# A change to a kernel

A Trainium2 kernel in raw Bass. Each change is traced through the code before it is run; then its result is given, and at the end why.

## The inputs

From the reference program:

~~~python
kernel_name = 'mk_xattn_seq_d1_seqx_r2_a89edc'
_drawn_inputs = setup_inputs
def setup_inputs(seed: int=0):
    np.random.seed(seed)
    _w = jnp.asarray
    def _rec_inputs():
        import jax
        import jax.numpy as jnp
        _rk = jax.random.key(seed)
        x = -0.0003929 + 0.9999 * jax.random.normal(jax.random.fold_in(_rk, 1), (16, 512, 512), jnp.float32)
        _lenS = 512 - jax.random.randint(jax.random.fold_in(_rk, 7), (16,), 0, max(1, 512 // 4) + 1, jnp.int32)
        _lenS2 = 512 - jax.random.randint(jax.random.fold_in(_rk, 8), (16,), 0, max(1, 512 // 4) + 1, jnp.int32)
        _ctx_1024P = jax.random.normal(jax.random.fold_in(_rk, 11), (16, 16, 512), jnp.float32)
        _ctx_1024c = jax.random.dirichlet(jax.random.fold_in(_rk, 511), 0.3 * jnp.ones((16,), jnp.float32), (16, 512))
        _ctx_1024t = jnp.einsum('bsk,bkd->bsd', _ctx_1024c, _ctx_1024P)
        _ctx_1024t = _ctx_1024t * jax.lax.rsqrt(jnp.mean(jnp.square(_ctx_1024t)) + 1e-12) * 0.953939
        ctx_1024 = 0.000227908 + 0.99994 * (_ctx_1024t + 0.3 * jax.random.normal(jax.random.fold_in(_rk, 611), (16, 512, 512), jnp.float32))
        itok_BxS_0_255 = jax.random.randint(jax.random.fold_in(_rk, 12), (16, 512), 0, 128, jnp.int32)
        return (x, ctx_1024, itok_BxS_0_255)
    x, ctx_1024, itok_BxS_0_255 = _rec_inputs()
    def _L0_xattn_setup():
        import jax, jax.numpy as jnp
        import numpy as np
        import math
        EPS_RMS = 1.1920929e-07
        EPS_DEN = 1e-06
        def rmsnorm(x, gamma):
            ms = jnp.mean(x * x, axis=-1, keepdims=True)
            return x * jax.lax.rsqrt(ms + EPS_RMS) * gamma
        key = jax.random.key(seed)
        ks = jax.random.split(key, 8)
        B, T, K, D = (4, 2048, 128, 512)
        x_tokens = jax.random.normal(ks[0], (B, T, D), dtype=jnp.float32)
        ctx = jax.random.normal(ks[1], (B, K, D), dtype=jnp.float32)
        idx = jnp.sort(jax.random.randint(ks[2], (B, T), 0, K), axis=-1)
        s = 1.0 / math.sqrt(D)
        Wq = jax.random.normal(ks[3], (D, D), dtype=jnp.float32) * s
        Wk = jax.random.normal(ks[4], (D, D), dtype=jnp.float32) * s
        Wv = jax.random.normal(ks[5], (D, D), dtype=jnp.float32) * s
        Wo = jax.random.normal(ks[6], (D, D), dtype=jnp.float32) * s
        return {'x_tokens': x_tokens, 'ctx': ctx, 'ctx_index_per_token': idx, 'gamma_q': jnp.ones((D,), jnp.float32), 'gamma_kv': jnp.ones((D,), jnp.float32), 'Wq': Wq, 'Wk': Wk, 'Wv': Wv, 'Wo': Wo}
    _L0_xattn_all = _L0_xattn_setup()
    _L0_xattn_in = {k: v for k, v in _L0_xattn_all.items() if k in ('gamma_q', 'gamma_kv', 'Wq', 'Wk', 'Wv', 'Wo')}
    del _L0_xattn_all
    return {'x': x, 'ctx_1024': ctx_1024, 'itok_BxS_0_255': itok_BxS_0_255, 'L0_xattn_gamma_q': _L0_xattn_in['gamma_q'], 'L0_xattn_gamma_kv': _L0_xattn_in['gamma_kv'], 'L0_xattn_Wq': _L0_xattn_in['Wq'], 'L0_xattn_Wk': _L0_xattn_in['Wk'], 'L0_xattn_Wv': _L0_xattn_in['Wv'], 'L0_xattn_Wo': _L0_xattn_in['Wo']}
def setup_inputs(seed=0):
    import zlib
    import numpy as np
    out = dict(_drawn_inputs(seed))
    spreads = {'L0_xattn_gamma_q': (1.0, 0.2), 'L0_xattn_gamma_kv': (1.0, 0.2)}
    factors = {}
    for name, (base, spread) in spreads.items():
        noise = np.random.default_rng([zlib.crc32(name.encode()), seed]).standard_normal(out[name].shape)
        drawn = base * np.exp(spread * noise) if base else spread * noise
        out[name] = jnp.asarray(drawn.astype(out[name].dtype))
    for name, factor in factors.items():
        out[name] = (out[name] * factor).astype(out[name].dtype)
    return out
~~~

## The kernel

This version passes the check below. Parts that the changes do not touch are left out, as marked.

~~~python
from contextlib import ExitStack
import concourse.bass as bass
from concourse import mybir
F32 = mybir.dt.float32
F32R = mybir.dt.float32r
BF16 = mybir.dt.bfloat16
I32 = mybir.dt.int32
ALU = mybir.AluOpType
ACT = mybir.ActivationFunctionType
AX = mybir.AxisListType
EPS_RMS = 1.1920929e-07
EPS_DEN = 1e-06
B, S, D, NK, NH = 16, 512, 512, 512, 16
P = 128
HD = D // NH
C = D // P
G = C
KT = NK // P
KF = P + 2
GUARD = EPS_DEN * HD
WQ, WK, WV, WO = range(4)
HI, LO = 0, 1
TERMS = ((HI, HI), (LO, HI), (HI, LO))
def xattn_program(nc, xT, cT, c128T, idx, gq, gkv, wqT, wkT, wvT, woT, outT):
# ... lines 25 to 28 left out
    with ExitStack() as ctx:
        def sb(name, shape, dt=F32, where=ctx):
            return where.enter_context(nc.sbuf_tensor(name, shape, dt))
# ... lines 32 to 36 left out
        ones = sb("ones", [P, P])
# ... lines 38 to 67 left out
        x_in = sb("x_in", [P, 2, S])
        x_hi = sb("x_hi", [P, C, S], F32R)
        x_lo = sb("x_lo", [P, C, S], F32R)
        x_sq = sb("x_sq", [P, S])
# ... lines 72 to 84 stand in the diff
        v128 = sb("v128", [P, G, B])
        weights = stage[:].rearrange("p a (b v) s -> p (a b) v s", v=2)
# ... lines 87 to 93 stand in the diff
        r = sb("r", [P, 2, S])
        on_hi_n = sb("on_hi_n", [P, C, S], F32R)
        on_lo_n = sb("on_lo_n", [P, C, S], F32R)
        res = sb("res", [P, 2, S])
        ps = ctx.enter_context(nc.psum_tensor("ps", [P, 8, 512], F32))
        w_part = (w_hi, w_lo)
# ... lines 100 to 113 left out
        x_loaded, res_loaded, stored, keys_moved = (two(n) for n in
                                                    ("x_loaded", "res_loaded", "stored", "keys_moved"))
        ctx_loaded, idx_loaded_n = one("ctx_loaded idx_loaded_n")
        s_done, av_done, last_key_done, q_done, k_done, v_done, o_done, ss_done, guard_done, v128_done = one(
            "s_done av_done last_key_done q_done k_done v_done o_done ss_done guard_done v128_done")
        m_ready, e1_ready, o_ready, acc_ready, den_step, r_ready, guard_ready, last_key_built = one(
            "m_ready e1_ready o_ready acc_ready den_step r_ready guard_ready last_key_built")
        rms_step, mask_step, k_lo_ready, q_lo_ready, out_ready, v128_ready = one(
            "rms_step mask_step k_lo_ready q_lo_ready out_ready v128_ready")
        w_ready, x_hi_ready, x_sq_ready, csq_ready, root_ready, kn_hi_ready, k_hi_ready = one(
            "w_ready x_hi_ready x_sq_ready csq_ready root_ready kn_hi_ready k_hi_ready")
        q_hi_ready, v_ready, on_hi_ready = one("q_hi_ready v_ready on_hi_ready")
        settled_count, x_lo_ready, x_sum_step, e_ready, on_ready, on_lo_ready, zeroed = one(
            "settled_count x_lo_ready x_sum_step e_ready on_ready on_lo_ready zeroed")
        CHUNK_TERMS = [(c, pw, pm) for c in range(C) for pw, pm in TERMS]
        def project(out, w, g, moving_hi, moving_lo):
            moving = (moving_hi, moving_lo)
            for n, (c, part_w, part_m) in enumerate(CHUNK_TERMS):
# ... lines 132 to 147 stand in the diff
            sp.wait_ge(k_lo_ready, c * 2 + half + 1)
            settled(sp)
            for u in range(2):
                for quad in range(4):
                    j = 2 * u + quad % 2
                    sp.dma_start(
                        keys[HD * quad:HD * (quad + 1), :].rearrange("p (g j) l k -> p g j l k", j=4)
                        [:, 2 * half:2 * half + 2, j].bitcast(F32),
# ... lines 156 to 238 stand in the diff
            if not (isinstance(b, int) and b == 0 and s == 0):
                pe.wait_ge(m_ready, b * 8 + 2 * s + u - 1)
            if u == 0:
                pe.wait_ge(q_lo_ready, b * 4 + s + 1)
                pe.wait_ge(keys_moved[s // 2], b * 128 + 128)
            for v in range(2):
                for part in (HI, LO):
                    last = nc.tensor.matmul(ps[:, 2 * u + v], keys[:, 4 * s + 2 * u + v, part, 0:P],
                                            queries[:, 2 * s + u], start=part == HI, stop=part == LO)
            last.then_inc(s_done, 1)
        def sums(pe, b, g):
# ... lines 250 to 260 left out
            for j in range(4):
                last = nc.tensor.matmul(ps[HD * j:HD * (j + 1), DEN], den_rows[:, g],
                                        weights[:, (2 * g + j // 2) % 4, j % 2],
                                        start=g == 0, stop=g == G - 1)
            last.then_inc(av_done, 1)
        def last_key_scores(pe, b, s):
            pe.wait_ge(last_key_built, b * 2 + s // 2 + 1)
# ... lines 268 to 390 stand in the diff
            if u == 0 and s == 0:
                dve.wait_ge(mask_step, b * 4 + 4)
            if not (isinstance(b, int) and b == 0 and s < 2):
                dve.wait_ge(av_done, b * 4 + s - 1)
            nc.vector.scalar_tensor_tensor(
                out=weights[:, (2 * s + u) % 4], in0=ps[:, 2 * u:2 * u + 2], scalar=0.0,
                in1=mask[:, par].unsqueeze(1).broadcast_to([P, 2, S]),
                op0=ALU.max, op1=ALU.mult).then_inc(m_ready, 1)
        def masked_last_key(dve, b, par, s):
            dve.wait_ge(last_key_done, b * 4 + s + 1)
# ... lines 401 to 407 stand in the diff
            dve.wait_ge(e_ready, b * 4 + g + 1)
            first = isinstance(b, int) and b == 0
            if not first:
                dve.wait_ge(on_ready, b * 4 + g - 3)
            nc.vector.scalar_tensor_tensor(
                out=o[:, g], in0=e[:, g % 2], scalar=v128[:, g, bass.ds(b, 1)], in1=ps[:, AV],
                op0=ALU.mult, op1=ALU.add).then_inc(o_ready, 1)
            if g == 0:
                if not first:
                    dve.wait_ge(r_ready, b * 4)
                nc.vector.tensor_scalar(den[:], e[:, g % 2], den_sel[:, HD * g:HD * g + 1], None, ALU.mult)\
                    .then_inc(acc_ready, 1)
            else:
                dve.wait_ge(acc_ready, b * 4 + g)
# ... lines 422 to 432 stand in the diff
            if g == 0:
                dve.wait_ge(den_step, b * 3 + 3)
            if not (isinstance(b, int) and b == 0 and g < 2):
# ... lines 436 to 447 stand in the diff
                dve.wait_ge(last_key_done, c * 4 + 2 * half - 2)
            for u in range(2):
                for part in (HI, LO):
                    src = (keys[:, 8 * half:8 * half + 8, part, P:P + 1]
# ... lines 452 to 455 left out
                    last = nc.vector.tensor_copy(dst, src.bitcast(F32))
            last.then_inc(last_key_built, 1)
        def rms_sum(dve, k, n):
            dve.wait_ge(csq_ready, k + 1)
            if not (isinstance(k, int) and k == 0):
# ... lines 461 to 470 stand in the diff
            nc.vector.tensor_tensor(rms_t[:, 0:n], rms_r[:, 0:n], rms_r[:, 0:n], ALU.mult).then_inc(rms_step, 1)
            dve.wait_ge(rms_step, k * 8 + 4)
            nc.vector.scalar_tensor_tensor(out=rms_t[:, 0:n], in0=rms_t[:, 0:n], scalar=-0.5, in1=rms_a[:, 0:n],
                                           op0=ALU.mult, op1=ALU.mult).then_inc(rms_step, 1)
            dve.wait_ge(rms_step, k * 8 + 5)
            nc.vector.scalar_tensor_tensor(out=rms_t[:, 0:n], in0=rms_t[:, 0:n], scalar=1.5, in1=rms_r[:, 0:n],
                                           op0=ALU.add, op1=ALU.mult).then_inc(rms_step, 1)
            dve.wait_ge(rms_step, k * 8 + 6)
# ... lines 479 to 484 stand in the diff
        def keys_low(dve, c, half):
# ... lines 486 to 498 stand in the diff
            dve.wait_ge(idx_loaded_n, c * 16 + 16)
            if not (isinstance(c, int) and c == 0):
                dve.wait_ge(m_ready, c * 8 - 4)
                dve.wait_ge(e1_ready, c * 4 - 2 + 2 * n)
            nc.vector.tensor_scalar(out, idx_in[:], high, None, ALU.is_le).then_inc(mask_step, 1)
            dve.wait_ge(mask_step, c * 4 + 2 * n + 1)
            nc.vector.scalar_tensor_tensor(out=out, in0=idx_in[:], scalar=low, in1=out,
                                           op0=ALU.is_ge, op1=ALU.mult).then_inc(mask_step, 1)
        def make_mask_keys(dve, c, par):
# ... lines 508 to 595 stand in the diff
            nc.scalar.activation(w, w, ACT.Square).then_inc(w_ready, 1)
        def x_high(act, c, k):
            act.wait_ge(x_loaded[k % 2], c * 32 + 16 * (k // 2) + 16)
            if k == 0 and not (isinstance(c, int) and c == 0):
                act.wait_ge(q_done, c * 4)
            nc.scalar.activation(x_hi[:, k], x_in[:, k % 2], ACT.Copy).then_inc(x_hi_ready, 1)
        def x_square(act, c, k):
            if k == 0:
                if not (isinstance(c, int) and c == 0):
                    act.wait_ge(guard_done, c)
            elif k > 1:
                act.wait_ge(x_sum_step, c * 3 + k - 1)
            elif not (isinstance(c, int) and c == 0):
                act.wait_ge(x_sum_step, c * 3)
            nc.scalar.activation(x_sum[:] if k == 0 else x_sq[:], x_in[:, k % 2], ACT.Square)\
                .then_inc(x_sq_ready, 1)
        def ctx_square(act, k, n):
# ... lines 613 to 618 stand in the diff
            nc.scalar.activation(rms_y[:, 0:n], rms_a[:, 0:n], ACT.Sqrt).then_inc(root_ready, 1)
        def kn_high(act, k, n):
            act.wait_ge(rms_step, k * 8 + 7)
# ... lines 622 to 626 left out
            nc.scalar.activation(kn_hi[:, :, 0:n], ctx_in[:, :, 0:n], ACT.Copy).then_inc(kn_hi_ready, 1)
        def keys_high(act, c, half):
            act.wait_ge(k_done, c * 2 + half + 1)
# ... lines 630 to 690 stand in the diff
            kn_high(act, 0, B)
            for k in range(C):
                x_high(act, 0, k)
                x_square(act, 0, k)
# ... lines 695 to 706 stand in the diff
        def x_low(pool, c, k):
            pool.wait_ge(x_hi_ready, c * 4 + k + 1)
            nc.gpsimd.tensor_tensor(x_lo[:, k], x_in[:, k % 2], x_hi[:, k].bitcast(F32), ALU.subtract)\
                .then_inc(x_lo_ready, 1)
        def add_square(pool, c, k):
            pool.wait_ge(x_sq_ready, c * 4 + k + 1)
            if k > 1:
                pool.wait_ge(x_sum_step, c * 3 + k - 1)
            nc.gpsimd.tensor_tensor(x_sum[:], x_sum[:], x_sq[:], ALU.add).then_inc(x_sum_step, 1)
        def square_last_key(pool, b, s):
            pool.wait_ge(e1_ready, b * 4 + s + 1)
            nc.gpsimd.tensor_tensor(e[:, s % 2], e[:, s % 2], e[:, s % 2], ALU.mult).then_inc(e_ready, 1)
        def normalize(pool, b, g):
            pool.wait_ge(r_ready, b * 4 + g + 1)
            pool.wait_ge(o_ready, b * 4 + g + 1)
            nc.gpsimd.tensor_tensor(r[:, g % 2], o[:, g], r[:, g % 2], ALU.mult).then_inc(on_ready, 1)
        def output_low(pool, b, g):
# ... lines 724 to 746 stand in the diff
            nc.gpsimd.memset(keys[:].bitcast(F32), 0.0).then_inc(zeroed, 1)
            nc.gpsimd.memset(last_key[:].bitcast(F32), 0.0).then_inc(zeroed, 1)
            for k in range(C):
                x_low(pool, 0, k)
# ... lines 751 to 759 stand in the diff
                     + [f"{n}{t}" for t in range(KT) for n in ("below", "mask")]
                     + [n for g in range(G) for n in [f"m{g}{t}" for t in range(KT)]
                        + [f"den{g}", f"inv{g}", f"on{g}", f"on_lo{g}"]]
# ... lines 763 to 1048 left out
~~~

## The check

Each version is built for the chip and then run in the instruction-level simulator with its race detector on. The run must end, and the outputs must be finite and agree with the reference within bounds. A version can fail by a data race, a semaphore race, a deadlock, NaN or inf, wrong values, a read of memory that it has not written, or a refusal by the build. The simulator fills memory that was never written with NaN and refuses most reads of bytes that still belong to an earlier tile. The race detector takes semaphore waits and drains, with what follows from them, as order. Queue order serves between TensorE's matmuls and transposes, except in the row-tile case below; on another engine it does not order a compute instruction's write after an earlier compute instruction's read, whatever the distance. It also counts as data races, when nothing orders them, two engines on one PSUM bank and 32-partition quadrant, reads included; two matmuls from different row tiles of one tiling mode into one bank and quadrant; and two Pool instructions in which different Q7 cores both read or both write the same 16 partitions, the cores being counted from each operand's start partition. A wait on an engine's compute instruction covers its earlier compute instructions. Most reads of SBUF or PSUM bytes last written under another tensor's name are refused, padding included.

## Change 1, to the kernel above

~~~diff
--- before.py
+++ after.py
@@ -72,13 +72,13 @@
         x_sum = sb("x_sum", [P, S])
         queries = sb("queries", [P, 2 * G, S], F32R)
         ctx_in = sb("ctx_in", [P, C, KF])
-        csq = sb("csq", [P, C, KF])
         csum = sb("csum", [P, KF])
         rms_a, rms_r, rms_t = (sb(f"rms_{n}", [P, KF]) for n in "art")
         rms_y = csum
         kn_hi = sb("kn_hi", [P, C, KF], F32R)
         kn_lo = sb("kn_lo", [P, C, KF], F32R)
         k_parts = sb("k_parts", [P, G, 2, KF], F32R)
+        csq = k_parts[:, :, 0].bitcast(F32)
         keys = sb("keys", [P, NH, 2, KF], F32R)
         last_key = sb("last_key", [P, 2 * G, 2, P], F32R)
         values = sb("values", [P, D])
@@ -87,7 +87,7 @@
         idx_in = sb("idx_in", [P, S], I32)
         mask = sb("mask", [P, 2, S], BF16)
         mask_last = sb("mask_last", [P, S], BF16)
-        guard = sb("guard", [P, S])
+        guard = sb("guard", [P, 2, S])
         e = sb("e", [P, 2, S])
         o = sb("o", [P, G, S])
         den = sb("den", [P, S])
@@ -132,16 +132,21 @@
                 last = nc.tensor.matmul(out, w_part[part_w][:, w, c, g * P:(g + 1) * P], moving[part_m][:, c],
                                         start=n == 0, stop=n == len(CHUNK_TERMS) - 1)
             return last
-        BANK = (6, 7)
+        Q_BANK, K_BANK, O_BANK, LAST_KEY_BANK = (6, 7, 6, 6), (6, 7), (6, 7, 6, 7), (6, 6, 7, 7)
+        V_BANK, RMS_BANK, GUARD_BANK, V128_BANK = 7, 7, 6, 6
         AV, DEN = 4, 5
         def batches(eng, step):
-            step(eng, 0, 0, False, True)
-            step(eng, 1, 1, True, True)
+            step(eng, 0, 0)
+            step(eng, 1, 1)
             with eng.Fori(0, (B - 4) // 2) as k:
-                step(eng, k * 2 + 2, 0, True, True)
-                step(eng, k * 2 + 3, 1, True, True)
-            step(eng, B - 2, 0, True, True)
-            step(eng, B - 1, 1, True, False)
+                step(eng, k * 2 + 2, 0)
+                step(eng, k * 2 + 3, 1)
+            step(eng, B - 2, 0)
+            step(eng, B - 1, 1)
+        def has_before(b, n):
+            return not isinstance(b, int) or b - n >= 0
+        def has_after(b, n):
+            return not isinstance(b, int) or b + n < B
         def settled(eng):
             eng.sem_inc(settled_count, 1)
         def move_keys(sp, c, half):
@@ -156,83 +161,90 @@
                         k_parts[HD * j:HD * (j + 1), 2 * half:2 * half + 2].bitcast(F32)).then_inc(keys_moved[half], 16)
         def load_x(sp, c, k):
             sp.dma_start(x_in[:, k % 2], x_dram[bass.ds(c, 1), :, k].squeeze(0)).then_inc(x_loaded[k % 2], 16)
-        def load_ctx_idx(sp, c):
+        def load_ctx(sp, c):
             sp.dma_start(ctx_in[:], c_dram[bass.ds(c, 1), :, :, 0:KF].squeeze(0)).then_inc(ctx_loaded, 16)
+        def load_idx(sp, c):
             sp.dma_start(idx_in[:], idx[bass.ds(c, 1)].partition_broadcast(P).squeeze(1))\
                 .then_inc(idx_loaded_n, 16)
         def load_residual(sp, b, g):
-            if g >= 2:
-                sp.wait_ge(stored[g % 2], b * 32 + 16)
+            if g >= 2 or has_before(b, 1):
+                sp.wait_ge(stored[g % 2], b * 32 + 16 * (g // 2))
                 settled(sp)
             sp.dma_start(res[:, g % 2], x_dram[bass.ds(b, 1), :, g].squeeze(0)).then_inc(res_loaded[g % 2], 16)
         def store_output(sp, b, g):
             sp.wait_ge(out_ready, b * 4 + g + 1)
             settled(sp)
             sp.dma_start(out_dram[bass.ds(b, 1), :, g].squeeze(0), res[:, g % 2]).then_inc(stored[g % 2], 16)
-        def sync_step(sp, b, par, has_prev, has_next):
+        def load_x_when_free(sp, c, k, n):
+            sp.wait_ge(x_lo_ready, n + 1)
+            settled(sp)
+            sp.wait_ge(x_sq_ready, n + 1)
+            settled(sp)
+            load_x(sp, c, k)
+        def store_and_load_residuals(sp, b):
+            for g in range(2):
+                store_output(sp, b, g)
+                load_residual(sp, b, g + 2)
+        def sync_step(sp, b, par):
             c = b + 1
-            if has_next:
-                sp.wait_ge(rms_step, c * 8 + 8)
+            if has_after(b, 1):
+                for k in range(2, 4):
+                    load_x_when_free(sp, c, k, c * 4 + k - 2)
+            if has_before(b, 2):
+                for g in range(2, 4):
+                    store_output(sp, b - 2, g)
+            if has_before(b, 1):
+                for g in range(2):
+                    load_residual(sp, b - 1, g)
+            if has_after(b, 2):
+                for k in range(2):
+                    load_x_when_free(sp, c + 1, k, c * 4 + k + 2)
+                sp.wait_ge(rms_step, c * 8 + 16)
                 settled(sp)
-                sp.wait_ge(mask_step, c * 4)
-                settled(sp)
-                load_ctx_idx(sp, c)
-                for k in range(2):
-                    sp.wait_ge(x_lo_ready, b * 4 + k + 3)
-                    settled(sp)
-                    sp.wait_ge(x_sq_ready, b * 4 + k + 3)
-                    settled(sp)
-                    load_x(sp, c, k)
-            if has_prev:
-                load_residual(sp, b - 1, 0)
-                load_residual(sp, b - 1, 1)
-            if has_next:
-                for k in range(2, 4):
-                    sp.wait_ge(x_lo_ready, c * 4 + k - 1)
-                    settled(sp)
-                    sp.wait_ge(x_sq_ready, c * 4 + k - 1)
-                    settled(sp)
-                    load_x(sp, c, k)
+                load_ctx(sp, c + 1)
+            if has_after(b, 1):
                 sp.wait_ge(s_done, b * 8 + 4)
                 settled(sp)
                 sp.wait_ge(last_key_built, b * 2 + 1)
                 settled(sp)
                 move_keys(sp, c, 0)
-            if has_prev:
-                for g in range(4):
-                    store_output(sp, b - 1, g)
-                    if g < 2:
-                        load_residual(sp, b - 1, g + 2)
-            if has_next:
                 sp.wait_ge(s_done, b * 8 + 8)
                 settled(sp)
                 sp.wait_ge(last_key_built, b * 2 + 2)
                 settled(sp)
                 move_keys(sp, c, 1)
-            if has_prev:
-                for i in range(2):
-                    sp.wait_ge(stored[i], b * 32)
-                    settled(sp)
+            if has_after(b, 2):
+                sp.wait_ge(mask_step, c * 4 + 4)
+                settled(sp)
+                load_idx(sp, c + 1)
+            if has_before(b, 1):
+                store_and_load_residuals(sp, b - 1)
         def narrow_sync(sp):
             sp.dma_start(ctx_in[:, :, 0:B], c128T.rearrange("(c p) b -> p c b", p=P)).then_inc(ctx_loaded, 16)
             for k in range(2):
                 load_x(sp, 0, k)
+            load_idx(sp, 0)
             sp.wait_ge(rms_step, 8)
-            load_ctx_idx(sp, 0)
+            load_ctx(sp, 0)
             for k in range(2, 4):
-                sp.wait_ge(x_lo_ready, k - 1)
-                sp.wait_ge(x_sq_ready, k - 1)
-                load_x(sp, 0, k)
+                load_x_when_free(sp, 0, k, k - 2)
+            for k in range(2):
+                load_x_when_free(sp, 1, k, k + 2)
+            sp.wait_ge(rms_step, 16)
+            load_ctx(sp, 1)
             sp.wait_ge(zeroed, 2)
             for half in range(2):
                 move_keys(sp, 0, half)
+            sp.wait_ge(mask_step, 4)
+            load_idx(sp, 1)
             batches(sp, sync_step)
+            for g in range(2, 4):
+                store_output(sp, B - 2, g)
             for g in range(2):
                 load_residual(sp, B - 1, g)
-            for g in range(4):
+            store_and_load_residuals(sp, B - 1)
+            for g in range(2, 4):
                 store_output(sp, B - 1, g)
-                if g < 2:
-                    load_residual(sp, B - 1, g + 2)
             for i in range(2):
                 sp.wait_ge(stored[i], 32 * B)
         def scores(pe, b, s, u):
@@ -268,123 +280,132 @@
             n = 0
             for u in range(2):
                 for part in (HI, LO):
-                    last = nc.tensor.matmul(ps[:, BANK[int(s > 0)]], last_key[:, 2 * s + u, part],
+                    last = nc.tensor.matmul(ps[:, LAST_KEY_BANK[s]], last_key[:, 2 * s + u, part],
                                             queries[:, 2 * s + u], start=n == 0, stop=n == 3)
                     n += 1
             last.then_inc(last_key_done, 1)
-        def pe_queries(pe, c, g, bank):
+        def pe_queries(pe, c, g):
             if g == 0:
                 pe.wait_ge(x_lo_ready, c * 4 + 4)
-            project(ps[:, BANK[bank]], WQ, g, x_hi, x_lo).then_inc(q_done, 1)
-        def pe_keys(pe, c, half, bank):
+            project(ps[:, Q_BANK[g]], WQ, g, x_hi, x_lo).then_inc(q_done, 1)
+        def pe_keys(pe, c, half):
             for gi in range(2):
-                last = project(ps[:, BANK[bank], 256 * gi:256 * gi + KF], WK, 2 * half + gi, kn_hi, kn_lo)
+                last = project(ps[:, K_BANK[half], 256 * gi:256 * gi + KF], WK, 2 * half + gi, kn_hi, kn_lo)
             last.then_inc(k_done, 1)
-        def pe_output(pe, b, g, bank):
-            project(ps[:, BANK[bank]], WO, g, on_hi_n, on_lo_n).then_inc(o_done, 1)
-        def pe_rms(pe, k, n, bank):
+        def pe_values(pe):
+            for n, (ch, part_w, part_k) in enumerate(CHUNK_TERMS):
+                last = nc.tensor.matmul(ps[:, V_BANK], (kn_hi, kn_lo)[part_k][:, ch, 0:P],
+                                        w_part[part_w][:, WV, ch], start=n == 0, stop=n == len(CHUNK_TERMS) - 1)
+            last.then_inc(v_done, 1)
+        def pe_output(pe, b, g):
+            project(ps[:, O_BANK[g]], WO, g, on_hi_n, on_lo_n).then_inc(o_done, 1)
+        def pe_rms(pe, k, n):
             pe.wait_ge(rms_step, k * 8 + 1)
-            nc.tensor.matmul(ps[:, BANK[bank], 0:n], ones[:], csum[:, 0:n], start=True, stop=True)\
+            nc.tensor.matmul(ps[:, RMS_BANK, 0:n], ones[:], csum[:, 0:n], start=True, stop=True)\
                 .then_inc(ss_done, 1)
-        def pe_step(pe, b, par, has_prev, has_next):
+        def pe_guard(pe, c):
+            pe.wait_ge(x_sum_step, c * 3 + 3)
+            nc.tensor.matmul(ps[:, GUARD_BANK], ones[:], x_sum[:], start=True, stop=True).then_inc(guard_done, 1)
+        def pe_step(pe, b, par):
             c = b + 1
             scores(pe, b, 0, 0)
             scores(pe, b, 0, 1)
+            if has_before(b, 1):
+                sums(pe, b - 1, 3)
             pe.wait_ge(q_lo_ready, b * 4 + 4)
-            pe.wait_ge(x_sum_step, b * 3 + 3)
-            nc.tensor.matmul(ps[:, BANK[1]], ones[:], x_sum[:], start=True, stop=True).then_inc(guard_done, 1)
-            if has_prev:
-                sums(pe, b - 1, 3)
             last_key_scores(pe, b, 0)
-            pe.wait_ge(e1_ready, b * 4 + 1)
-            for n, (ch, part_w, part_k) in enumerate(CHUNK_TERMS):
-                last = nc.tensor.matmul(ps[:, BANK[0]], (kn_hi, kn_lo)[part_k][:, ch, 0:P],
-                                        w_part[part_w][:, WV, ch], start=n == 0, stop=n == len(CHUNK_TERMS) - 1)
-            last.then_inc(v_done, 1)
+            if has_before(b, 2):
+                pe.wait_ge(out_ready, b * 4 - 6)
+            elif has_before(b, 1):
+                pe.wait_ge(e1_ready, b * 4)
+            pe_values(pe)
+            if has_before(b, 2):
+                pe.wait_ge(e1_ready, b * 4 + 1)
+                pe_output(pe, b - 2, 2)
+                pe.wait_ge(v_ready, b + 1)
+                pe_output(pe, b - 2, 3)
             scores(pe, b, 1, 0)
             scores(pe, b, 1, 1)
             sums(pe, b, 0)
-            pe.wait_ge(guard_ready, b + 1)
+            if has_before(b, 2):
+                pe.wait_ge(out_ready, b * 4 - 5)
+            else:
+                pe.wait_ge(e1_ready, b * 4 + 1)
             last_key_scores(pe, b, 1)
-            if has_next:
-                pe.wait_ge(v_ready, b + 1)
-                pe_rms(pe, c + 1, KF, 0)
+            if has_before(b, 2):
+                pe.wait_ge(out_ready, b * 4 - 4)
+            if has_after(b, 1):
+                pe_rms(pe, c + 1, KF)
                 pe.wait_ge(e1_ready, b * 4 + 2)
-                pe_queries(pe, c, 0, 1)
+                pe_queries(pe, c, 0)
                 pe.wait_ge(rms_step, c * 8 + 10)
-                pe_queries(pe, c, 1, 0)
+                pe_queries(pe, c, 1)
+                pe.wait_ge(q_lo_ready, c * 4 + 1)
+                pe_guard(pe, c)
             scores(pe, b, 2, 0)
             scores(pe, b, 2, 1)
             sums(pe, b, 1)
-            if has_next:
-                pe.wait_ge(q_lo_ready, c * 4 + 1)
-            else:
-                pe.wait_ge(e1_ready, b * 4 + 2)
+            if has_after(b, 1):
+                pe.wait_ge(q_lo_ready, c * 4 + 2)
             last_key_scores(pe, b, 2)
-            if has_next:
-                pe.wait_ge(q_lo_ready, c * 4 + 2)
+            if has_after(b, 1):
+                pe.wait_ge(guard_ready, c + 1)
                 pe.wait_ge(rms_step, c * 8 + 16)
-                pe_keys(pe, c, 0, 0)
+                pe_keys(pe, c, 0)
                 pe.wait_ge(e1_ready, b * 4 + 3)
-                pe_keys(pe, c, 1, 1)
+                pe_keys(pe, c, 1)
                 pe.wait_ge(k_lo_ready, c * 2 + 1)
-                pe_queries(pe, c, 2, 0)
-            if has_prev:
-                pe.wait_ge(on_lo_ready, b * 4)
-                if has_next:
-                    pe.wait_ge(k_lo_ready, c * 2 + 2)
-                else:
-                    pe.wait_ge(e1_ready, b * 4 + 3)
-                pe_output(pe, b - 1, 0, 1)
-                if has_next:
-                    pe.wait_ge(q_lo_ready, c * 4 + 3)
-                else:
-                    pe.wait_ge(v_ready, b + 1)
-                pe_output(pe, b - 1, 1, 0)
+                pe_queries(pe, c, 2)
             scores(pe, b, 3, 0)
             scores(pe, b, 3, 1)
             sums(pe, b, 2)
-            if has_prev:
-                pe.wait_ge(out_ready, b * 4 - 3)
+            if has_after(b, 1):
+                pe.wait_ge(k_lo_ready, c * 2 + 2)
             else:
-                pe.wait_ge(k_lo_ready, c * 2 + 2)
+                pe.wait_ge(e1_ready, b * 4 + 3)
             last_key_scores(pe, b, 3)
-            if has_prev:
-                pe.wait_ge(out_ready, b * 4 - 2)
-                pe_output(pe, b - 1, 2, 0)
+            if has_before(b, 1):
+                pe.wait_ge(on_lo_ready, b * 4)
+                if has_after(b, 1):
+                    pe.wait_ge(q_lo_ready, c * 4 + 3)
+                pe_output(pe, b - 1, 0)
                 pe.wait_ge(e1_ready, b * 4 + 4)
-                pe_output(pe, b - 1, 3, 1)
-            if has_next:
-                if has_prev:
-                    pe.wait_ge(out_ready, b * 4 - 1)
+                pe_output(pe, b - 1, 1)
+            if has_after(b, 1):
+                if has_before(b, 1):
+                    pe.wait_ge(out_ready, b * 4 - 3)
                 else:
                     pe.wait_ge(q_lo_ready, c * 4 + 3)
-                pe_queries(pe, c, 3, 0)
+                pe_queries(pe, c, 3)
         def narrow_pe(pe):
-            pe_rms(pe, 0, B, 0)
+            pe_rms(pe, 0, B)
             pe.wait_ge(rms_step, 8)
             for g in range(G):
-                last = project(ps[:, BANK[1], B * g:B * (g + 1)], WV, g, kn_hi[:, :, 0:B], kn_lo[:, :, 0:B])
+                last = project(ps[:, V128_BANK, B * g:B * (g + 1)], WV, g, kn_hi[:, :, 0:B], kn_lo[:, :, 0:B])
             last.then_inc(v128_done, 1)
-            pe_rms(pe, 1, KF, 0)
+            pe_rms(pe, 1, KF)
             pe.wait_ge(v128_ready, 1)
-            pe_queries(pe, 0, 0, 1)
+            pe_queries(pe, 0, 0)
             pe.wait_ge(rms_step, 10)
-            pe_queries(pe, 0, 1, 0)
+            pe_queries(pe, 0, 1)
+            pe.wait_ge(q_lo_ready, 1)
+            pe_guard(pe, 0)
             pe.wait_ge(rms_step, 16)
+            pe.wait_ge(guard_ready, 1)
+            pe_keys(pe, 0, 0)
             pe.wait_ge(q_lo_ready, 2)
-            pe_keys(pe, 0, 0, 0)
-            pe_keys(pe, 0, 1, 1)
+            pe_keys(pe, 0, 1)
             pe.wait_ge(k_lo_ready, 1)
-            pe_queries(pe, 0, 2, 0)
+            pe_queries(pe, 0, 2)
             pe.wait_ge(q_lo_ready, 3)
-            pe_queries(pe, 0, 3, 0)
+            pe_queries(pe, 0, 3)
             batches(pe, pe_step)
             sums(pe, B - 1, 3)
-            pe.wait_ge(on_lo_ready, 4 * B)
-            for g in range(G):
-                pe.wait_ge(out_ready, 4 * B - 4 + max(g - 1, 0))
-                pe_output(pe, B - 1, g, 1 - g % 2)
+            for b, g in ((B - 2, 2), (B - 2, 3), (B - 1, 0), (B - 1, 1), (B - 1, 2), (B - 1, 3)):
+                if b == B - 1 and g == 0:
+                    pe.wait_ge(on_lo_ready, 4 * B)
+                pe.wait_ge(out_ready, b * 4 + g - 1)
+                pe_output(pe, b, g)
         def masked_scores(dve, b, par, s, u):
             n = b * 8 + 2 * s + u
             dve.wait_ge(s_done, n + 1)
@@ -401,7 +422,7 @@
             if not (isinstance(b, int) and b == 0 and s < 2):
                 dve.wait_ge(acc_ready, b * 4 + s - 1)
             nc.vector.scalar_tensor_tensor(
-                out=e[:, s % 2], in0=ps[:, BANK[int(s > 0)]], scalar=0.0, in1=mask_last[:],
+                out=e[:, s % 2], in0=ps[:, LAST_KEY_BANK[s]], scalar=0.0, in1=mask_last[:],
                 op0=ALU.max, op1=ALU.mult).then_inc(e1_ready, 1)
         def add_last_key(dve, b, g):
             dve.wait_ge(av_done, b * 4 + g + 1)
@@ -422,11 +443,12 @@
                 nc.vector.scalar_tensor_tensor(
                     out=den[:], in0=e[:, g % 2], scalar=den_sel[:, HD * g:HD * g + 1], in1=den[:],
                     op0=ALU.mult, op1=ALU.add).then_inc(acc_ready, 1)
-        def denominators(dve, b):
+        def denominators(dve, b, par):
             dve.wait_ge(acc_ready, b * 4 + 4)
             nc.vector.tensor_tensor(den[:], ps[:, DEN], den[:], ALU.add).then_inc(den_step, 1)
             dve.wait_ge(den_step, b * 3 + 1)
-            nc.vector.tensor_tensor(den[:], den[:], guard[:], ALU.max).then_inc(den_step, 1)
+            nc.vector.tensor_tensor(den[:], den[:], guard[:, par], ALU.max).then_inc(den_step, 1)
+        def invert_denominators(dve, b):
             dve.wait_ge(den_step, b * 3 + 2)
             nc.vector.reciprocal(den[:], den[:]).then_inc(den_step, 1)
         def spread(dve, b, g):
@@ -436,12 +458,12 @@
                 dve.wait_ge(on_lo_ready, b * 4 + g - 1)
             settled(dve)
             nc.vector.stream_shuffle(r[:, g % 2], den[:], [8 * g] * HD).then_inc(r_ready, 1)
-        def dve_guard(dve, b):
-            dve.wait_ge(guard_done, b + 1)
-            if not (isinstance(b, int) and b == 0):
-                dve.wait_ge(den_step, b * 3 - 1)
-            nc.vector.tensor_scalar(guard[:], ps[:, BANK[1]], GUARD / D, GUARD * EPS_RMS, ALU.mult, ALU.add)\
-                .then_inc(guard_ready, 1)
+        def dve_guard(dve, c, par):
+            dve.wait_ge(guard_done, c + 1)
+            if has_before(c, 2):
+                dve.wait_ge(den_step, c * 3 - 4)
+            nc.vector.tensor_scalar(guard[:, par], ps[:, GUARD_BANK], GUARD / D, GUARD * EPS_RMS,
+                                    ALU.mult, ALU.add).then_inc(guard_ready, 1)
         def build_last_key(dve, c, half):
             dve.wait_ge(keys_moved[half], c * 128 + 128)
             if not (isinstance(c, int) and c == 0):
@@ -461,10 +483,11 @@
                 dve.wait_ge(rms_step, k * 8)
             nc.vector.tensor_reduce(csum[:, 0:n], csq[:, :, 0:n].rearrange("p c k -> p k c"),
                                     axis=AX.X, op=ALU.add).then_inc(rms_step, 1)
+        def rms_mean(dve, k, n):
+            dve.wait_ge(ss_done, k + 1)
+            nc.vector.tensor_scalar(rms_a[:, 0:n], ps[:, RMS_BANK, 0:n], 1.0 / D, EPS_RMS, ALU.mult, ALU.add)\
+                .then_inc(rms_step, 1)
         def rms_scale(dve, k, n):
-            dve.wait_ge(ss_done, k + 1)
-            nc.vector.tensor_scalar(rms_a[:, 0:n], ps[:, BANK[0], 0:n], 1.0 / D, EPS_RMS, ALU.mult, ALU.add)\
-                .then_inc(rms_step, 1)
             dve.wait_ge(root_ready, k + 1)
             nc.vector.reciprocal(rms_r[:, 0:n], rms_y[:, 0:n]).then_inc(rms_step, 1)
             dve.wait_ge(rms_step, k * 8 + 3)
@@ -479,6 +502,7 @@
             nc.vector.tensor_tensor(ctx_in[:, :, 0:n], ctx_in[:, :, 0:n],
                                     rms_t[:, 0:n].unsqueeze(1).broadcast_to([P, C, n]), ALU.mult)\
                 .then_inc(rms_step, 1)
+        def kn_low(dve, k, n):
             dve.wait_ge(kn_hi_ready, k + 1)
             nc.vector.tensor_tensor(kn_lo[:, :, 0:n], ctx_in[:, :, 0:n], kn_hi[:, :, 0:n].bitcast(F32),
                                     ALU.subtract).then_inc(rms_step, 1)
@@ -486,13 +510,13 @@
             dve.wait_ge(k_hi_ready, c * 2 + half + 1)
             nc.vector.tensor_tensor(
                 k_parts[:, 2 * half:2 * half + 2, LO],
-                ps[:, BANK[half]].rearrange("p (g k) -> p g k", g=2)[:, :, 0:KF],
+                ps[:, K_BANK[half]].rearrange("p (g k) -> p g k", g=2)[:, :, 0:KF],
                 k_parts[:, 2 * half:2 * half + 2, HI].bitcast(F32), ALU.subtract).then_inc(k_lo_ready, 1)
-        def queries_low(dve, c, g, bank):
+        def queries_low(dve, c, g):
             dve.wait_ge(q_hi_ready, c * 4 + g + 1)
             for u in range(2):
                 at, to = slice(64 * u, 64 * u + 64), slice(64 - 64 * u, 128 - 64 * u)
-                last = nc.vector.tensor_tensor(queries[to, 2 * g + u], ps[at, BANK[bank]],
+                last = nc.vector.tensor_tensor(queries[to, 2 * g + u], ps[at, Q_BANK[g]],
                                                queries[at, 2 * g + u].bitcast(F32), ALU.subtract)
             last.then_inc(q_lo_ready, 1)
         def make_mask(dve, c, out, n, low, high):
@@ -508,88 +532,104 @@
             make_mask(dve, c, mask[:, par], 0, low_high[:, 0, 0:1], low_high[:, 1, 0:1])
         def make_mask_last(dve, c):
             make_mask(dve, c, mask_last[:], 1, float(P - 1), float(P + 1))
-        def add_residual(dve, b, g, bank):
+        def add_residual(dve, b, g):
             dve.wait_ge(o_done, b * 4 + g + 1)
             dve.wait_ge(res_loaded[g % 2], b * 32 + 16 * (g // 2) + 16)
-            nc.vector.tensor_tensor(res[:, g % 2], ps[:, BANK[bank]], res[:, g % 2], ALU.add).then_inc(out_ready, 1)
-        def dve_step(dve, b, par, has_prev, has_next):
+            nc.vector.tensor_tensor(res[:, g % 2], ps[:, O_BANK[g]], res[:, g % 2], ALU.add).then_inc(out_ready, 1)
+        def dve_step(dve, b, par):
             c = b + 1
             masked_scores(dve, b, par, 0, 0)
+            queries_low(dve, b, 3)
             masked_scores(dve, b, par, 0, 1)
-            if has_prev:
+            if has_before(b, 1):
                 add_last_key(dve, b - 1, 3)
-                denominators(dve, b - 1)
-            dve_guard(dve, b)
             masked_last_key(dve, b, par, 0)
+            if has_before(b, 1):
+                denominators(dve, b - 1, 1 - par)
+            if has_after(b, 1):
+                rms_sum(dve, c + 1, KF)
             build_last_key(dve, b, 1)
-            if has_next:
-                rms_sum(dve, c + 1, KF)
+            if has_before(b, 1):
+                invert_denominators(dve, b - 1)
+            if has_before(b, 2):
+                add_residual(dve, b - 2, 2)
+                add_residual(dve, b - 2, 3)
             masked_scores(dve, b, par, 1, 0)
             masked_scores(dve, b, par, 1, 1)
+            add_last_key(dve, b, 0)
             masked_last_key(dve, b, par, 1)
-            if has_next:
+            if has_after(b, 1):
+                rms_mean(dve, c + 1, KF)
+            if has_before(b, 1):
+                spread(dve, b - 1, 0)
+            if has_after(b, 1):
                 rms_scale(dve, c + 1, KF)
-            if has_prev:
-                spread(dve, b - 1, 0)
+            if has_before(b, 1):
                 spread(dve, b - 1, 1)
-            if has_next:
-                queries_low(dve, c, 0, 1)
-                queries_low(dve, c, 1, 0)
-            if has_prev:
+            if has_after(b, 1):
+                kn_low(dve, c + 1, KF)
+                queries_low(dve, c, 0)
+                queries_low(dve, c, 1)
+                dve_guard(dve, c, 1 - par)
+            masked_scores(dve, b, par, 2, 0)
+            masked_scores(dve, b, par, 2, 1)
+            if has_before(b, 1):
                 spread(dve, b - 1, 2)
                 spread(dve, b - 1, 3)
-            add_last_key(dve, b, 0)
-            masked_scores(dve, b, par, 2, 0)
-            masked_scores(dve, b, par, 2, 1)
+            add_last_key(dve, b, 1)
             masked_last_key(dve, b, par, 2)
-            add_last_key(dve, b, 1)
-            if has_next:
+            if has_after(b, 1):
                 keys_low(dve, c, 0)
+                make_mask_keys(dve, c, 1 - par)
                 keys_low(dve, c, 1)
-                queries_low(dve, c, 2, 0)
-                make_mask_keys(dve, c, 1 - par)
-            if has_prev:
-                add_residual(dve, b - 1, 0, 1)
-                add_residual(dve, b - 1, 1, 0)
+                queries_low(dve, c, 2)
             masked_scores(dve, b, par, 3, 0)
             masked_scores(dve, b, par, 3, 1)
+            add_last_key(dve, b, 2)
             masked_last_key(dve, b, par, 3)
-            add_last_key(dve, b, 2)
-            if has_prev:
-                add_residual(dve, b - 1, 2, 0)
-                add_residual(dve, b - 1, 3, 1)
-            if has_next:
+            if has_after(b, 1):
                 make_mask_last(dve, c)
-                queries_low(dve, c, 3, 0)
                 build_last_key(dve, c, 0)
+            if has_before(b, 1):
+                add_residual(dve, b - 1, 0)
+                add_residual(dve, b - 1, 1)
         def narrow_dve(dve):
             dve.wait_ge(wlo_ready, 4)
             rms_sum(dve, 0, B)
+            rms_mean(dve, 0, B)
             rms_scale(dve, 0, B)
+            kn_low(dve, 0, B)
             dve.wait_ge(v128_done, 1)
-            nc.vector.tensor_copy(v128[:], ps[:, BANK[1], 0:G * B].rearrange("p (g b) -> p g b", g=G))\
+            nc.vector.tensor_copy(v128[:], ps[:, V128_BANK, 0:G * B].rearrange("p (g b) -> p g b", g=G))\
                 .then_inc(v128_ready, 1)
             dve.wait_ge(v128_ready, 1)
             dve.wait_ge(low_high_ready, 1)
             dve.wait_ge(den_sel_ready, 1)
             rms_sum(dve, 1, KF)
+            rms_mean(dve, 1, KF)
             rms_scale(dve, 1, KF)
+            kn_low(dve, 1, KF)
             make_mask_keys(dve, 0, 0)
             make_mask_last(dve, 0)
-            queries_low(dve, 0, 0, 1)
-            queries_low(dve, 0, 1, 0)
+            queries_low(dve, 0, 0)
+            queries_low(dve, 0, 1)
+            dve_guard(dve, 0, 0)
             keys_low(dve, 0, 0)
             keys_low(dve, 0, 1)
-            queries_low(dve, 0, 2, 0)
-            queries_low(dve, 0, 3, 0)
+            queries_low(dve, 0, 2)
             build_last_key(dve, 0, 0)
             batches(dve, dve_step)
             add_last_key(dve, B - 1, 3)
-            denominators(dve, B - 1)
-            for g in range(G):
-                spread(dve, B - 1, g)
-            for g in range(G):
-                add_residual(dve, B - 1, g, 1 - g % 2)
+            denominators(dve, B - 1, 1)
+            invert_denominators(dve, B - 1)
+            spread(dve, B - 1, 0)
+            spread(dve, B - 1, 1)
+            add_residual(dve, B - 2, 2)
+            add_residual(dve, B - 2, 3)
+            spread(dve, B - 1, 2)
+            spread(dve, B - 1, 3)
+            for g in range(G):
+                add_residual(dve, B - 1, g)
         def square_weights(act, b, s, u):
             act.wait_ge(m_ready, b * 8 + 2 * s + u + 1)
             w = weights[:, (2 * s + u) % 4]
@@ -613,6 +653,9 @@
             act.wait_ge(ctx_loaded, k * 16 + 16)
             if not (isinstance(k, int) and k == 0):
                 act.wait_ge(rms_step, k * 8 - 7)
+            if not (isinstance(k, int) and k < 2):
+                for half in range(2):
+                    act.wait_ge(keys_moved[half], k * 128 - 128)
             nc.scalar.activation(csq[:, :, 0:n], ctx_in[:, :, 0:n], ACT.Square).then_inc(csq_ready, 1)
         def root(act, k, n):
             act.wait_ge(rms_step, k * 8 + 2)
@@ -630,61 +673,63 @@
             if not (isinstance(c, int) and c == 0):
                 act.wait_ge(keys_moved[half], c * 128)
             nc.scalar.activation(k_parts[:, 2 * half:2 * half + 2, HI],
-                                 ps[:, BANK[half]].rearrange("p (g k) -> p g k", g=2)[:, :, 0:KF],
+                                 ps[:, K_BANK[half]].rearrange("p (g k) -> p g k", g=2)[:, :, 0:KF],
                                  ACT.Copy).then_inc(k_hi_ready, 1)
-        def queries_high(act, c, g, bank):
+        def queries_high(act, c, g):
             act.wait_ge(q_done, c * 4 + g + 1)
             for u in range(2):
                 at = slice(64 * u, 64 * u + 64)
-                last = nc.scalar.activation(queries[at, 2 * g + u], ps[at, BANK[bank]], ACT.Copy)
+                last = nc.scalar.activation(queries[at, 2 * g + u], ps[at, Q_BANK[g]], ACT.Copy)
             last.then_inc(q_hi_ready, 1)
         def values_out(act, b):
             act.wait_ge(v_done, b + 1)
-            nc.scalar.activation(values[:], ps[:, BANK[0]], ACT.Copy).then_inc(v_ready, 1)
+            nc.scalar.activation(values[:], ps[:, V_BANK], ACT.Copy).then_inc(v_ready, 1)
         def output_high(act, b, g):
             act.wait_ge(on_ready, b * 4 + g + 1)
             if g == 0 and not (isinstance(b, int) and b == 0):
                 act.wait_ge(o_done, b * 4)
             nc.scalar.activation(on_hi_n[:, g], r[:, g % 2], ACT.Copy).then_inc(on_hi_ready, 1)
-        def act_step(act, b, par, has_prev, has_next):
+        def act_step(act, b, par):
             c = b + 1
             square_weights(act, b, 0, 0)
             square_weights(act, b, 0, 1)
-            if has_next:
+            if has_after(b, 1):
                 ctx_square(act, c + 1, KF)
-                x_high(act, c, 0)
-                x_high(act, c, 1)
-                x_square(act, c, 0)
-                x_square(act, c, 1)
+                for k in range(2):
+                    x_high(act, c, k)
+                for k in range(2):
+                    x_square(act, c, k)
             values_out(act, b)
-            if has_next:
-                x_high(act, c, 2)
-                x_square(act, c, 2)
-                x_high(act, c, 3)
-                x_square(act, c, 3)
+            if has_after(b, 1):
+                for k in range(2, 4):
+                    x_high(act, c, k)
+                    x_square(act, c, k)
             square_weights(act, b, 1, 0)
             square_weights(act, b, 1, 1)
-            if has_next:
+            if has_after(b, 1):
                 root(act, c + 1, KF)
+            if has_before(b, 1):
+                output_high(act, b - 1, 0)
+            if has_after(b, 1):
                 kn_high(act, c + 1, KF)
-                queries_high(act, c, 0, 1)
-            if has_prev:
-                output_high(act, b - 1, 0)
-            if has_next:
-                queries_high(act, c, 1, 0)
-            if has_prev:
-                for g in range(1, G):
-                    output_high(act, b - 1, g)
+                queries_high(act, c, 0)
+            if has_before(b, 1):
+                output_high(act, b - 1, 1)
+            if has_after(b, 1):
+                queries_high(act, c, 1)
             square_weights(act, b, 2, 0)
             square_weights(act, b, 2, 1)
-            if has_next:
+            if has_before(b, 1):
+                output_high(act, b - 1, 2)
+                output_high(act, b - 1, 3)
+            if has_after(b, 1):
                 keys_high(act, c, 0)
                 keys_high(act, c, 1)
-                queries_high(act, c, 2, 0)
+                queries_high(act, c, 2)
             square_weights(act, b, 3, 0)
             square_weights(act, b, 3, 1)
-            if has_next:
-                queries_high(act, c, 3, 0)
+            if has_after(b, 1):
+                queries_high(act, c, 3)
         def narrow_act(act):
             ctx_square(act, 0, B)
             root(act, 0, B)
@@ -695,12 +740,12 @@
             ctx_square(act, 1, KF)
             root(act, 1, KF)
             kn_high(act, 1, KF)
-            queries_high(act, 0, 0, 1)
-            queries_high(act, 0, 1, 0)
+            queries_high(act, 0, 0)
+            queries_high(act, 0, 1)
             keys_high(act, 0, 0)
             keys_high(act, 0, 1)
-            queries_high(act, 0, 2, 0)
-            queries_high(act, 0, 3, 0)
+            queries_high(act, 0, 2)
+            queries_high(act, 0, 3)
             batches(act, act_step)
             for g in range(G):
                 output_high(act, B - 1, g)
@@ -724,23 +769,26 @@
             pool.wait_ge(on_hi_ready, b * 4 + g + 1)
             nc.gpsimd.tensor_tensor(on_lo_n[:, g], r[:, g % 2], on_hi_n[:, g].bitcast(F32), ALU.subtract)\
                 .then_inc(on_lo_ready, 1)
-        def pool_step(pool, b, par, has_prev, has_next):
+        def normalize_groups(pool, b, groups):
+            for g in groups:
+                normalize(pool, b, g)
+            for g in groups:
+                output_low(pool, b, g)
+        def pool_step(pool, b, par):
             c = b + 1
-            if has_next:
+            if has_after(b, 1):
                 x_low(pool, c, 0)
                 x_low(pool, c, 1)
+            square_last_key(pool, b, 0)
+            if has_after(b, 1):
                 add_square(pool, c, 1)
-            square_last_key(pool, b, 0)
-            if has_next:
-                x_low(pool, c, 2)
-                add_square(pool, c, 2)
-                x_low(pool, c, 3)
-                add_square(pool, c, 3)
+                for k in range(2, 4):
+                    x_low(pool, c, k)
+                    add_square(pool, c, k)
             square_last_key(pool, b, 1)
-            if has_prev:
-                for g in range(G):
-                    normalize(pool, b - 1, g)
-                    output_low(pool, b - 1, g)
+            if has_before(b, 1):
+                normalize_groups(pool, b - 1, (0, 1))
+                normalize_groups(pool, b - 1, (2, 3))
             square_last_key(pool, b, 2)
             square_last_key(pool, b, 3)
         def narrow_pool(pool):
@@ -751,9 +799,8 @@
                 if k:
                     add_square(pool, 0, k)
             batches(pool, pool_step)
-            for g in range(G):
-                normalize(pool, B - 1, g)
-                output_low(pool, B - 1, g)
+            normalize_groups(pool, B - 1, (0, 1))
+            normalize_groups(pool, B - 1, (2, 3))
         DVE_STEPS = (["x_lo", "x_sq", "x_sum", "guard"] + [f"q{g}" for g in range(G)]
                      + ["c_sq", "c_sum", "rms_a", "rms_r", "rms_t", "rms_u", "rms_inv", "kn", "kn_lo"]
                      + [f"k{g}" for g in range(G)] + [f"v{t}" for t in range(KT)]
~~~

### Trace

1. The hunks, in order.
 - `csq` loses its own buffer and becomes a view of `k_parts[:, :, 0]`; `guard` becomes `[P, 2, S]`.
 - `BANK` becomes named banks in 6 and 7. `batches` drops its flags, and `has_before`/`has_after` replace them.
 - SP: context and index loads are split and prefetched two batches ahead. Residual loads wait on `stored`. Stores of groups 2 and 3 slip by one batch.
 - PE: the guard matmul moves to the previous step, values go to bank 7, and outputs 2 and 3 run two steps late.
 - DVE: `masked_last_key` uses the new banks. `denominators` is split, with `invert_denominators` apart. `dve_guard` is indexed by `c`, and `rms_scale` is split into `rms_mean`, `rms_scale` and `kn_low`. `dve_step` is reordered: `add_last_key` moves earlier and the four `spread` calls are divided.
 - ACT: `ctx_square` waits on `keys_moved`; `output_high` calls are interleaved differently.
 - Pool: `normalize_groups`, and the square order is changed.

2. The `csq` alias. Can `ctx_square` overwrite key parts that are still being moved? In step b it runs with k = b+2 and waits `keys_moved[half] >= k * 128 - 128`. For b=0 that is 128, which is batch 0's eight DMAs of 16 for that half. For b=5 it is 768, six batches. `move_keys` itself follows `k_lo_ready`, so the DVE read of HI is covered. In the other direction, `keys_high(c)` follows `k_done`, and PE issues keys only after `rms_step >= c * 8 + 16`, past `rms_sum`. For k=0 and k=1 no keys have been made yet. The view keeps the tensor's name. This closes.

3. SP counts. `load_residual(b, 0)` waits `stored[0] >= b * 32`, two stores of 16 for each earlier batch. In step 2, `store_output(sp, 0, 2)` comes first, then `load_residual(sp, 1, 0)` wants 32: stores (0,0) and (0,2). The last trip of the loop is b = 13, and `has_after(b, 2)` loads batch 15, the last. At b = 14 the literal gives false. `load_idx(c + 1)` follows `mask_step >= c * 4 + 4`. The counts close.

4. Banks on PE in step b.
 - Bank 6 holds Q3(b), read by `q_lo_ready` b*4+4; LK0, read by e1 b*4+1; O2(b-2), read by out_ready b*4-5; LK1, read by e1 b*4+2. Q0, guard, K0, Q2, O0 and Q3 follow, each behind its reader's wait.
 - Bank 7 holds V, O3(b-2), RMS, Q1, LK2, K1, LK3 and O1. V waits out_ready b*4-6, which is O1(b-2). O3 waits `v_ready`.
 - For b<2, RMS follows V with no printed `v_ready` wait. `sums(b, 0)` reads `values`, but its lines 250 to 260 are left out. The base printed no other PE wait on `v_ready` before that use, so a wait there is likely, though those lines are not visible.

5. Guard halves. `dve_guard(dve, c, 1 - par)` writes the parity of c = b+1, and `denominators(dve, b - 1, 1 - par)` reads the parity of b-1, filled two steps before. The overwrite waits `den_step >= c * 3 - 4`, the maximum step of c-2. The read follows a DVE wait on a later DVE instruction (`den_step` b*3+1), so the write has completed. This closes.

6. `den` with the new order. Who frees `den` before the next batch starts it again? The unchanged body of `add_last_key` says, for g = 0: `if not first: dve.wait_ge(r_ready, b * 4)`, ahead of `nc.vector.tensor_scalar(den[:], ...).then_inc(acc_ready, 1)`. `r_ready` rises once per `spread`, by `nc.vector.stream_shuffle(...).then_inc(r_ready, 1)`. The value b*4 therefore needs `spread(dve, b - 1, 3)`.

7. Where are the spreads now? Before the change `dve_step` issued `spread` 0 to 3 of b-1 and only then `add_last_key(dve, b, 0)`. After it the order is `masked_scores(dve, b, par, 1, 1)`, `add_last_key(dve, b, 0)`, `masked_last_key(dve, b, par, 1)`, `rms_mean`, `spread(dve, b - 1, 0)`, `rms_scale`, `spread(dve, b - 1, 1)`, and, after the scores of s=2, `spread` 2 and 3. All four increments stand behind the wait, on the same queue.

8. Trips by hand. Step 0: `first` is true, so there is no wait, and `r_ready` stays 0 since `has_before(0, 1)` is false. Step 1: b is the literal 1, so `first` is false. DVE finishes `denominators(0)`, `invert_denominators(0)` and the scores of s=1, then in `add_last_key(dve, 1, 0)` waits `r_ready >= 4`. Its value is 0. The wait is ahead of every `spread(0, g)`.

9. Can another engine raise `r_ready`? The printed writers are `spread` alone, on DVE; `normalize` on Pool only waits for it. The part of `narrow_dve` ahead of `batches` holds no `spread`. The Trainium skill states that the VectorE queue is strict FIFO, so no later `stream_shuffle` can pass the wait. Does the diff touch this wait? The hunk before it ends at `add_last_key(dve, b, g)` and `dve.wait_ge(av_done, ...)`, and the next begins inside the `else` branch. The `r_ready` line is unchanged.

10. What is stopped? DVE holds in step 1 before the `o_ready` of group 0 could help: the `o` instruction is issued before the `den` wait, so one `o_ready` arrives, but Pool's `normalize(0, 0)` also needs `r_ready >= 1`. ACT then stops at `root`, which needs `rms_mean`, and PE at Q0(2), which needs `e1_ready` 6. Nothing returns to DVE.

11. Other order on DVE. `masked_last_key(b, 2)` waits acc b*4+1, supplied by `add_last_key(b, 0)` ahead of it. `queries_low(b, 3)` sits after the first `masked_scores`, which needs scores already issued by PE. The reordered Pool squares wait on earlier DVE work. None of these forms a second cycle.

12. Weighing. The remaining doubt is the unseen `v_ready` wait of step 4, a possible race at most. The self-wait on `r_ready` is certain on every schedule in batch 1: `den` cannot be restarted until four spreads have run, and those spreads are queued behind it. The forecast is a deadlock, met before any output is stored.

Verdict before the run: it deadlocks (chance of passing: 2 in 100).

### Result

The version deadlocked.

~~~text
DeadlockException: Deadlock detected!
simulate(): machine quiescent with 10 timeline(s) still parked — deadlock:
  Core 0: DVE waits for PL, PL waits for DVE.
  The program has branches, so an instruction said to be still to come may never run.
  Core 0: DVE is stuck at I-2122 (TensorScalarPtr, kernel.py:433): on_ready (Sem169) is 0 and must be >= 1. PL I-864 (TensorTensor, kernel.py:767) would add 1, but comes 2 instructions after I-861, where PL is stuck; 23 more instructions would add to it.
  Core 0: PL is stuck at I-861 (TensorTensor, kernel.py:763): e1_ready (Sem142) is 5 and must be >= 6. DVE I-2127 (TensorScalarPtr, kernel.py:424) would add 1, but comes 3 instructions after I-2122, where DVE is stuck; 18 more instructions would add to it.
  Core 0: ACT is stuck at I-1306 (Activation, kernel.py:662): rms_step (Sem149) is 25 and must be >= 26. DVE I-2129 (TensorScalarPtr, kernel.py:488) would add 1, but comes 4 instructions after I-2122, where DVE is stuck; 30 more instructions would add to it.
  Core 0: SP is stuck at I-195 (EventSemaphore, just before kernel.py:165): rms_step (Sem149) is 25 and must be >= 32. DVE I-2129 (TensorScalarPtr, kernel.py:488) would add 1, but com
~~~

## Trying a fix

Steps 7 and 8 found the moved call, but step 10 missed its earlier wait. DVE stands in `add_last_key(dve, 1, 0)` at the `o` instruction: `on_ready` is 0 and must reach b*4+g-3 = 1. Pool adds that 1 in `normalize(0, 0)`, behind `square_last_key(1, 1)`, whose wait needs `e1_ready` 6. That increment is `masked_last_key(1, 1)`, queued on DVE behind the blocked call. Even without that cycle, `normalize(0, 0)` needs `spread(0, 0)`, and the next wait, `r_ready >= 4`, needs all four spreads, queued later too. ACT at `rms_step` 26 and SP at 32 only follow; the SP line is cut. The change set it off by moving `add_last_key(dve, b, 0)` up in `dve_step`. A repair can put it after `spread(dve, b - 1, 3)` and before `add_last_key(dve, b, 1)`, keeping the divided spreads and both guarding waits.

~~~diff
--- before.py
+++ after.py
@@ -557,5 +557,4 @@
             masked_scores(dve, b, par, 1, 0)
             masked_scores(dve, b, par, 1, 1)
-            add_last_key(dve, b, 0)
             masked_last_key(dve, b, par, 1)
             if has_after(b, 1):
@@ -577,4 +576,5 @@
                 spread(dve, b - 1, 2)
                 spread(dve, b - 1, 3)
+            add_last_key(dve, b, 0)
             add_last_key(dve, b, 1)
             masked_last_key(dve, b, par, 2)
~~~

Now `masked_last_key(b, 1)` frees Pool, spreads 0 and 1 feed `normalize`, and `r_ready` reaches b*4 before `den` restarts. Scores of s=2 need only `av_done` b*4+1, from `sums(b, 0)`, and `masked_last_key(b, 2)` still follows the `acc_ready` it needs. PE's `sums(b, 1)` likely waits for `o_ready`, which comes before DVE needs its `av_done`. Counts and space are unchanged. A hidden race around the left-out waits, such as `v_ready`, is the remaining risk; a pass is more likely than not. Chance of passing: 73 in 100.

The patched version passed the check.

The pass confirms that batch 1 gets through and that the later call closes both waits. It cures the fault and keeps the divided spreads, but gives up the earlier start of group 0. "Scores of s=2 need only `av_done` b*4+1" is false: `dve.wait_ge(s_done, n + 1)` stands there too. The `sums` wait on `o_ready` was a guess at left-out lines. The patched version was not run on a chip.

## Why change 1 failed

An in-order queue cannot pass a wait whose increment, directly or through another engine, needs an instruction queued behind it. In `add_last_key` for g = 0 that wait is `dve.wait_ge(on_ready, b * 4 + g - 3)`.

In the first kernel `masked_last_key` with s=1 and all four spreads came before `add_last_key(dve, b, 0)`, so Pool could pass its square and normalize.

A chip would be harmed (not run): the Trainium skill's debugging page lists unsatisfiable semaphore waits as a cause of hangs, and its PSUM page calls the VectorE and GpSimdE queues strict FIFO.

The trace in hindsight. The forecast was right. Steps 6 to 9 found a real cycle at the right call, `add_last_key(dve, 1, 0)`, but not the wait met first.

Step 8's "waits `r_ready >= 4`" names a later obstacle. Step 10's "one `o_ready` arrives" is false: the `on_ready` wait precedes the `o` instruction. Pool is also held earlier than step 10 says, at its second square and not at `normalize`. Step 11's "The reordered Pool squares wait on earlier DVE work" is false: the square of s=1 waits on an instruction after the stuck one. Its "None of these forms a second cycle" is false too, since that square is part of the cycle that the run reports. Step 12 repeats the slip of step 8: DVE never reaches the `r_ready` wait of batch 1.

Step 4's doubt rested on left-out lines of `sums`. The patched version leaves the PE code as it was, and the check reported no race, so the doubt did not bear out in the simulator.

To carry over. When a call moves ahead of others on one in-order queue, list every wait in its body in issue order. For each, find the increment and follow its engine's queue back to see whether it needs something now queued behind that wait.
